# A change to a kernel

A Trainium2 kernel in raw Bass. Each change is traced through the code before it is run; then its result is given, and at the end why.

## The inputs

The reference program's inputs, by name, type and shape:

~~~text
x: float32 [1, 256, 512]
ctx_2048: float32 [1, 4096, 512]
L0_xattn_wq: float32 [512, 2048]
L0_xattn_wk: float32 [512, 512]
L0_xattn_wv: float32 [512, 512]
L0_xattn_wo: float32 [2048, 512]
L0_xattn_wk_ctx: float32 [512, 512]
L0_xattn_wv_ctx: float32 [512, 512]
L0_xattn_q_norm_w: float32 [128]
L0_xattn_k_norm_w: float32 [128]
L0_attn_W_in: float32 [2320, 512]
L0_attn_conv_w: float32 [1280, 4]
L0_attn_conv_b: float32 [1280]
L0_attn_dt_bias: float32 [16]
L0_attn_A_log: float32 [16]
L0_attn_D: float32 [16]
L0_attn_norm_weight: float32 [1024]
L0_attn_W_out: float32 [512, 1024]
L0_ffn_gate_w: float32 [512, 32]
L0_ffn_wg: float32 [32, 512, 192]
L0_ffn_wu: float32 [32, 512, 192]
L0_ffn_wd: float32 [32, 192, 512]
L0_ffn_sg: float32 [512, 384]
L0_ffn_su: float32 [512, 384]
L0_ffn_sd: float32 [384, 512]
~~~

## The kernel

This version passes the check below. Parts that the changes do not touch are left out, as marked.

~~~python
import numpy as np
import concourse.bass as bass
from concourse import mybir
F32 = mybir.dt.float32
F32R = mybir.dt.float32r
ALU = mybir.AluOpType
ACT = mybir.ActivationFunctionType
AX = mybir.AxisListType.X
P = 128
L, DM = 256, 512
TT = L // P
KD = DM // P
TC = 4096
NT = TC // P
NH, NKV, HD = 16, 4, 128
H2 = HD // 2
REP = NH // NKV
TK = TC + L
KTILES = TK // P
NPAIR = KTILES // 2
CH = 512
NCHK = TC // CH + 1
SCALE = 1.0 / float(np.sqrt(HD))
BATCH = 256
NBATCH = TC // BATCH
BT = BATCH // P
NCR = 3
PIECE = 1024
NPIECE = -(-TK // PIECE)
MASKED = -3.0e38
NW = 6
NSTEP = NW * TT
FIRST_OWN = 2
NPT = 4
NEXP = 4
EXP_STEP = 1024
LAG = 3
INVERT_AT, SPREAD_AT = 6, 12
WO_FROM = 4
WO_HEADS = 4
DI, NS, MH, MP = 1024, 128, 16, 64
DX = DI + 2 * NS
DCONV = 4
PAD = DCONV - 1
NCT = DX // P
PAIRS = (8, 0, 2, 4, 6)
NE, FE, TOPK, FS = 32, 192, 6, 384
NFS = FS // P
NFT = NFS + NE * FE // P
NRAW, NHL = 5, 5
DOWN_LAG = 2
PRODUCTS = ((0, 0), (0, 1), (1, 0))
SCORES_AT = (2, 1, 2, 1, 1, 2, 1, 1, 2, 1, 1, 2, 1, 1, 1, 0, 0)
EXPS_AT = (1, 0, 1, 1, 0, 1, 0, 1, 0, 1, 0, 1, 1, 1, 0, 1, 0)
LATE_CHUNKS = (NCHK - 3, NCHK - 2)
EARLY_CHUNKS = tuple(c for c in range(NCHK) if c not in LATE_CHUNKS)
class Region:
    def __init__(self, nc, base, size):
        self.nc, self.base, self.size, self.used = nc, base, size, 0
    def take(self, name, shape, dtype=F32, parts=P):
        n = 4 * int(np.prod(shape))
        n = (n + 31) // 32 * 32
        assert self.used + n <= self.size, (name, self.used, n, self.size)
        t = self.nc.alloc_sbuf_tensor_at(name, [parts, *shape], dtype, offset=self.base + self.used)
        self.used += n
        return t
    def again(self):
        return Region(self.nc, self.base, self.size)
class Port:
    def __init__(self, e):
        self.e = e
        self.seen = {}
    def wait_ge(self, sem, value):
        if self.seen.get(sem.name, 0) < value:
            self.seen[sem.name] = value
            self.e.wait_ge(sem, value)
class Plan:
    def __init__(self):
# ... lines 79 to 86 left out
        waiting = []
        for i, c in enumerate(EARLY_CHUNKS):
            self.add(0, 0, c, (0, 2, 6, 7)[i % 4])
        self.first = list(range(len(self.chunks)))
# ... lines 91 to 94 left out
        for qt in range(2):
# ... lines 96 to 119 left out
    def next_bank(self):
        self.turn += 1
        return (self.turn - 1) % 3
    def add(self, h, qt, c, bank=None):
        bank = self.next_bank() if bank is None else bank
        n = len(self.chunks)
        self.chunks.append((h, qt, c, bank))
        self.number[h, qt, c] = n
        self.bank_history[bank].append(("chunk", n))
        return n
    def part(self, h, qt, i):
        n = len(self.parts)
        self.parts.append((h, qt, i))
        self.part_number[h, qt, i] = n
        return n
    def before(self, bank, what):
        k = self.bank_history[bank].index(what)
        return self.bank_history[bank][k - 1] if k else None
    def last_chunk(self, h):
        return max(self.number[h, qt, c] for qt in range(2) for c in range(NCHK))
    def part_of(self, kt):
        return min(kt * P // EXP_STEP, NEXP - 1)
def heads(ap):
    return ap.rearrange("p (h d) -> p h d", h=4)
def per_head(ap, n=HD):
    return ap.unsqueeze(2).to_broadcast([P, 4, n])
def build_program(nc, t):
    from contextlib import ExitStack
    ctx = ExitStack()
    with ctx:
        def sem(name):
            return ctx.enter_context(nc.semaphore(name))
        plan = Plan()
        base = (nc.sbuf_base + 31) // 32 * 32
        sizes = dict(keep=12288, k=34816, v=34816, spare=16096, s01=34816, s23=34816, pt=12288, q=32768)
        region, at = {}, base
        for name, size in sizes.items():
            region[name] = Region(nc, at, size)
            at += size
        assert at <= nc.sbuf_usable_end, (at, nc.sbuf_usable_end)
        bank = [ctx.enter_context(nc.psum_tensor(f"bank{i}", [P, 512], F32)) for i in range(8)]
        k_spill = nc.dram_tensor("k_spill", (NKV, 2, HD, TK), F32).ap()
        v_spill = nc.dram_tensor("v_spill", (NKV, 2, P, KTILES, HD), F32).ap()
        keep = region["keep"]
        x_sb = keep.take("x_sb", [TT, DM])
        ident = keep.take("ident", [P])
        ones = keep.take("ones", [P])
        upto = keep.take("upto", [P])
        causal = keep.take("causal", [3 * P])
        power = keep.take("power", [P])
        stats = keep.take("stats", [TT, 6])
        moments = keep.take("moments", [TT, 2])
        shifted = keep.take("shifted", [TT, 1])
        rstd = keep.take("rstd", [TT, 1])
        conv_w = keep.take("conv_w", [NCT, DCONV])
        conv_b = keep.take("conv_b", [NCT])
        nw = keep.take("nw", [DI // P])
        dt_bias = keep.take("dt_bias", [MH])
        a_log = keep.take("a_log", [MH])
        d_all = keep.take("d_all", [MH])
        ea = keep.take("ea", [MH])
        gate_w = keep.take("gate_w", [KD, NE])
        front = Region(nc, region["k"].base, region["k"].size + region["v"].size)
        xn = Region(nc, front.base, 4096).take("xn", [TT, DM])
        squares = [front.take(f"squares{i}", [512]) for i in range(2)]
        normed = [front.take(f"normed{i}", [512]) for i in range(2)]
        turned = [front.take(f"turned{i}", [512]) for i in range(2)]
        w_raw = front.take("w_raw", [KD, 512])
        w_hl = [front.take(f"w_hl{i}", [2, KD, 512], F32R) for i in range(2)]
        xnT = front.take("xnT", [2, KD, L], F32R)
        rope_raw = front.take("rope_raw", [TT, 2, HD])
        w_norm = front.take("w_norm", [2, HD])
        rope = front.take("rope", [TT, 2, 2, HD])
        ssq = [front.take(f"ssq{i}", [4]) for i in range(2)]
        rs = [front.take(f"rs{i}", [4]) for i in range(2)]
        back = Region(nc, region["spare"].base, region["spare"].size + 2 * 34816 + region["pt"].size)
        w_ctx = [back.take("w_ctx_hi", [KD, 2, 512], F32R), back.take("w_ctx_lo", [KD, 2, 512], F32R)]
        ctx_raw = [back.take(f"ctx_raw{i}", [BT, KD, P]) for i in range(NCR)]
        ctx_hl = [back.take(f"ctx_hl{i}", [2, KD, P], F32R) for i in range(2)]
        k_sq = [back.take(f"k_sq{i}", [512]) for i in range(2)]
        k_normed = [back.take(f"k_normed{i}", [512]) for i in range(2)]
        k_ssq = [back.take(f"k_ssq{i}", [4]) for i in range(2)]
        k_rs = [back.take(f"k_rs{i}", [4]) for i in range(2)]
        k_w = back.take("k_w", [1])
        w_ctx_raw = Region(nc, back.base + back.used, 16384).take("w_ctx_raw", [KD, 2, 512])
        k_stage = [back.take(f"k_stage{i}", [NKV, 2, BATCH], F32R) for i in range(2)]
        v_stage = [back.take(f"v_stage{i}", [NKV, 2, BT, HD], F32R) for i in range(2)]
        qreg = region["q"]
        qT = [qreg.take("qT_hi", [NH, L], F32R), qreg.take("qT_lo", [NH, L], F32R)]
        late = [Region(nc, qreg.base + j * 4 * NH * L + 4 * (NH // 2) * L, 4 * (NH // 2) * L) for j in range(2)]
        k_self = [late[0].take(f"k_self{j}", [NKV, L], F32R) for j in range(2)]
        v_self = [late[1].take(f"v_self{j}", [TT, DM], F32R) for j in range(2)]
        kT = Region(nc, region["k"].base, 34816).take("kT", [2, TK], F32R)
        vN = Region(nc, region["v"].base, 34816).take("vN", [2, KTILES, HD], F32R)
        s_buf = [region["s01"].take(f"scores{i}", [TK]) for i in range(2)] + [region["s23"].take(f"scores{i}", [TK]) for i in range(2, 4)]
        sp_ = region["spare"]
        pT = [[reg.take(f"pT_hi{i}", [512], F32R), reg.take(f"pT_lo{i}", [512], F32R)] for i, reg in enumerate([region["pt"]] * 3 + [sp_])]
        chunk_max = [sp_.take(f"chunk_max{i}", [NCHK]) for i in range(4)]
        row_max = [sp_.take(f"row_max{i}", [1]) for i in range(4)]
        neg_max = [sp_.take(f"neg_max{i}", [1]) for i in range(4)]
        sums = [sp_.take(f"sums{i}", [2, NEXP]) for i in range(2)]
        den = [sp_.take(f"den{i}", [2, 1]) for i in range(2)]
        rden = [sp_.take(f"rden{i}", [2, 1]) for i in range(2)]
        diag = [sp_.take(f"diag{i}", [2, P]) for i in range(2)]
        rden_all = [sp_.take(f"rden_all{i}", [2 * P]) for i in range(2)]
        outT = [Region(nc, region["q"].base + 16384 * j, 16384).take(f"outT{j}", [NH, L], F32R) for j in range(2)]
        head_out = [sp_.take(f"head_out{i}", [L]) for i in range(2)]
        wo_sb = Region(nc, region["k"].base, 34816).take("wo_sb", [NH, DM])
        wo_lo = Region(nc, region["k"].base, 34816).take("wo_lo", [NH, DM], F32R)
        wo_hi = Region(nc, region["s01"].base, 34816).take("wo_hi", [NH, DM], F32R)
        w_xb = sp_.take("w_xb", [KD, 2 * NS + MH])
        m23 = region["s23"].again()
        uT = m23.take("uT", [KD, L])
        un = Region(nc, m23.base + 14464, 4096).take("un", [TT, DM])
        w_in = region["v"].again()
        w_z = w_in.take("w_z", [KD, DI])
        w_xa = w_in.take("w_xa", [KD, DI])
        x_pad = m23.take("x_pad", [NCT, PAD + L])
        xc = m23.take("xc", [NCT, L])
        gate = m23.take("gate", [TT, DI])
        mv = region["s01"].again()
        w_out = mv.take("w_out", [DI // P, DM])
        decays = [mv.take(f"decays{i}", [MH, P]) for i in range(2)]
        mp = region["pt"].again()
        xdt = [mp.take(f"xdt{i}", [MH, MP]) for i in range(2)]
        state = mp.take("state", [DI])
        y = Region(nc, region["q"].base + 24576, 8192).take("y", [TT, DI])
        xD = Region(nc, region["v"].base + 24576, 8192).take("xD", [TT, DI])
        xds = Region(nc, region["k"].base + 5 * 6144, 4096).take("xds", [DI])
        ms = Region(nc, region["v"].base + 32768, 2048)
        conv_acc = [(ms if i < 2 else mv).take(f"conv_acc{i}", [L]) for i in range(4)]
        dtb = [keep.take(f"dt{i}", [TT, MH]) for i in range(9)]
        cs = keep.take("cs", [TT, MH])
        ecs = keep.take("ecs", [MH])
        dec0 = keep.take("dec0", [MH])
        g_m = [keep.take(f"g_m{i}", [P]) for i in range(2)]
        b_nat = keep.take("b_nat", [NS])
        junk = Region(nc, m23.base, 4096).take("junk", [DI])
        yT = Region(nc, m23.base + 4096, 8192).take("yT", [DI // P, L])
        ysum = keep.take("ysum", [TT, 1])
        yrs = keep.take("yrs", [TT, 1])
        rr = region["k"].again()
        e_raw = [rr.take(f"e_raw{i}", [3, 512]) for i in range(NRAW)]
        hq, hs = region["q"].again(), Region(nc, region["v"].base, 24576)
        fs = Region(nc, region["spare"].base, region["spare"].size)
        e_hl = [reg.take(f"e_hl{i}", [2, 3, 512], F32R) for i, reg in enumerate([hq, hq, hs, hs, fs])]
        over_xc = Region(nc, m23.base + 14464, 10240)
        fn = over_xc.take("fn", [TT, DM])
# ... lines 268 to 271 left out
        flat_c = [over_yT.take(f"flat_c{i}", [4 * L], parts=1) for i in range(2)]
        comb = region["s01"].again().take("comb", [NE, L])
        fp = region["pt"].again()
        hid = [[fp.take(f"hid{i}_{j}", [L]) for j in range(2)] for i in range(2)]
        act_hl = [[fp.take(f"act{i}_{j}", [L], F32R) for j in range(2)] for i in range(3)]
# ... lines 277 to 286 left out
        first_in = [sem(f"in_first_then_e{s}") for s in range(BT)]
        ctx_in = [sem(f"in_ctx_then_e{i}") for i in range(NCR)]
        x_in, sides_in, w_raw_in = sem("in_x"), sem("in_sides"), sem("in_w_raw")
        k_out, v_out = [sem(f"out_k{i}") for i in range(2)], [sem(f"out_v{i}") for i in range(2)]
# ... lines 291 to 294 left out
        e_in, flat_in = ctx_in + first_in, [sem(f"in_flat{i}") for i in range(2)]
        ctx_total = [16 * (NBATCH // NCR)] * NCR + [16] * BT
        out_sent = sem("out_x")
        wc_hi, wc_lo, ctx_hi, ctx_lo, ctx_proj = sem("wc_hi"), sem("wc_lo"), sem("ctx_hi"), sem("ctx_lo"), sem("ctx_proj")
# ... lines 299 to 316 left out
        def own_index(n):
            return n if n < TT else n - TT
        def step_of(i):
            return divmod(i - FIRST_OWN, 2)
        def ctx_arrived(b):
            return ctx_in[b % NCR], 16 * (b // NCR + (1 if b % NCR else 0))
        def expert_parts(j):
            f0 = (j - NFS) * P
            return (f0 // FE, (f0 + H2) // FE)
        def mults(j):
            return sum(1 if len(set(expert_parts(i))) == 1 else 2 for i in range(NFS, j + 1))
        def wait_bank_after(port, b, what):
            prev = plan.before(b, what) if what else plan.bank_history[b][-1]
            if prev is None:
                port.wait_ge(*{0: (kn_done, NT - 1), 1: (kn_done, NT), 2: (v_lo, NT - 1), 6: (own_nm, NSTEP - TT), 7: (own_lo, NSTEP - TT)}[b])
            elif prev[0] == "chunk":
                port.wait_ge(maxed, prev[1] + 1)
            else:
                port.wait_ge(rden_done, prev[1] + 1)
        H15 = NH - 1
        BANK_X = {(0, 0): 2, (0, 1): 5, (1, 0): 7, (1, 1): 4}
        BANK_DEC = {(0, 0): (1, 3), (0, 1): (4, 6), (1, 0): (5, 1), (1, 1): (7, 0)}
        BANK_Y = {(0, 0): 3, (0, 1): 6, (1, 0): 6, (1, 1): 7}
        NUM = {(0, 0): 0, (0, 1): 1, (1, 0): 2, (1, 1): 3}
        v_, ex_, den2_, s_, s2_, ac_, rl_, dt_, dA_ = (d[:, :, :] for d in dtb)
        def pe_program(e):
            pe = Port(e)
            def three(dst, lhs, rhs, first=True, last=True):
                for m, (a, w) in enumerate(PRODUCTS):
                    done = e.matmul(dst, lhs(a), rhs(w), start=first and m == 0, stop=last and m == 2)
                return done
            def turn_rows(n, tt, src):
                b = 6 + tt
                for k in range(KD):
                    done = e.transpose(bank[b][:, k * P:(k + 1) * P], src[:, tt, k * P:(k + 1) * P], ident[:, :])
                done.then_inc(ln_turned, 1)
            def project(i):
# ... lines 354 to 357 left out
                for k in range(KD):
                    for n, (a, w) in enumerate(PRODUCTS):
                        pe.wait_ge((wc_hi, wc_lo)[w], k + 1)
                        pe.wait_ge((ctx_hi, ctx_lo)[a], i + 1)
# ... lines 362 to 365 left out
            def turn(i):
                z, tb = i % 2, 4 + i % 2
                pe.wait_ge(kn_done, i + 1)
                if i >= 2:
                    pe.wait_ge(ks_lo, i - 1)
                for g in range(NKV):
                    done = e.transpose(bank[tb][:, g * P:(g + 1) * P], k_normed[z][:, g * HD:(g + 1) * HD], ident[:, :])
                done.then_inc(k_turned, 1)
            def own_project(n):
# ... lines 375 to 386 left out
            def own_turn(n):
                if n // TT == 1:
                    return
                m, z = own_index(n), n % 2
                pe.wait_ge(own_rot, 4 * (m + 1))
                if m >= 1:
                    pe.wait_ge(own_lo, m)
                for h in range(4):
                    done = e.transpose(bank[7][:, h * P:(h + 1) * P], normed[z][:, h * HD:(h + 1) * HD], ident[:, :])
                done.then_inc(own_turned, 1)
            for i in range(NT):
                project(i)
                if i == 1:
                    pe.wait_ge(consts, 8)
                    for tt in range(TT):
                        pe.wait_ge(ln_out, tt + 1)
                        turn_rows(tt, tt, xn)
                if i >= 1:
                    turn(i - 1)
                n, half = step_of(i)
                if 1 <= n <= NSTEP and half == 0:
                    own_turn(n - 1)
                if 0 <= n < NSTEP and half == 0:
                    own_project(n)
            def score(s):
                h, qt, c, b = plan.chunks[s]
                g, lo = h // REP, c * CH
                n = CH if c < NCHK - 1 else L
                pe.wait_ge(k_in[c // 2], 16 * (g + 1))
                if g == 0 and c // 2 == NPIECE - 2:
                    pe.wait_ge(k_tail, 1)
                pe.wait_ge(own_lo, NSTEP - TT)
                wait_bank_after(pe, b, ("chunk", s))
                three(bank[b][:, 0:n], lambda a: qT[a][:, h, qt * P:(qt + 1) * P], lambda w: kT[:, w, lo:lo + n]).then_inc(scored, 1)
            def turn_weights(h, kk):
                n, z = h * NPAIR + kk, h % 2
                tb = (3, 4, 7)[n % 3]
                if n >= 3:
                    pe.wait_ge(p_lo, n - 2)
                elif n == 0:
                    pe.wait_ge(v_lo, NT)
                elif n == 1:
                    pe.wait_ge(ks_lo, NT - 1)
                else:
                    pe.wait_ge(maxed, plan.first[3] + 1)
                for i, (kt, qt) in enumerate([(kt, qt) for kt in (2 * kk, 2 * kk + 1) for qt in range(2)]):
                    pe.wait_ge(expd, plan.part_number[h, qt, plan.part_of(kt)] + 1)
                    done = e.transpose(bank[tb][:, i * P:(i + 1) * P], s_buf[2 * z + qt][:, kt * P:(kt + 1) * P], ident[:, :])
                done.then_inc(pturned, 1)
            def weigh(n):
                h, kk = divmod(n, NPAIR)
                g, z = h // REP, h % 2
                ring = pT[n % NPT]
                pe.wait_ge(p_lo, n + 1)
                pe.wait_ge(v_in[kk // 4], 16 * (g + 1))
                if kk == 0:
                    if h == 0:
                        pe.wait_ge(ks_lo, NT)
                    elif h == 1:
                        pe.wait_ge(maxed, plan.first[6] + 1)
                    else:
                        pe.wait_ge(ho, h - 1)
                for i, kt in enumerate((2 * kk, 2 * kk + 1)):
                    done = three(bank[5 + z][:, 0:L], lambda v: vN[:, v, kt, :], lambda p: ring[p][:, i * L:(i + 1) * L],
                                 kt == 0, kt == KTILES - 1)
                done.then_inc(pv, 1)
            def spread_sums(h):
                b = plan.spread_bank[h]
                pe.wait_ge(inv, 4 * (h + 1))
                wait_bank_after(pe, b, ("spread", h))
                e.matmul(bank[b][:, 0:L], ones[:, :], diag[h % 2][:, :, :].rearrange("p a b -> p (a b)"), start=True, stop=True).then_inc(spread, 1)
            for s in plan.first:
                score(s)
            turn(NT - 1)
            for s in plan.second + plan.third + plan.ahead:
                score(s)
            for h in range(NH):
                for kk in range(NPAIR):
                    turn_weights(h, kk)
                    for s in plan.in_step[h, kk]:
                        score(s)
                    n = h * NPAIR + kk
                    if n >= LAG:
# ... lines 470 to 474 left out
            for tt in range(TT):
                wait_bank_after(pe, tt, None)
                for h in range(NH):
# ... lines 478 to 482 left out
                    pe.wait_ge(oT_lo, h + 1)
                    for m, (a, w) in enumerate([(0, wo_hi), (0, wo_lo), (1, wo_hi)]):
                        done = e.matmul(bank[tt][:, :], outT[a][:, h, tt * P:(tt + 1) * P], w[:, h, :],
                                        start=h == 0 and m == 0, stop=h == NH - 1 and m == 2)
                done.then_inc(wo_done, 1)
            def project_z(tt, c):
                b = (3, 4)[c]
                pe.wait_ge(uT_done, tt + 1)
                pe.wait_ge(w_z_in, 16)
                if tt:
                    pe.wait_ge(gated_z, c + 1)
                else:
                    pe.wait_ge(p_lo, NH * NPAIR)
                for k in range(KD):
                    done = e.matmul(bank[b][:, :], uT[:, k, tt * P:(tt + 1) * P], w_z[:, k, c * 512:(c + 1) * 512], start=k == 0, stop=k == KD - 1)
                done.then_inc(zp, 1)
# ... lines 499 to 508 left out
            done.then_inc(dt_mm, 1)
            for n, lo in enumerate(PAIRS):
                b = n % 3
                if lo == 8:
# ... lines 513 to 536 left out
            pe.wait_ge(xpad_done, 4)
            e.transpose(bank[0][:, 0:P], xc[:, 8, 0:P], ident[:, :]).then_inc(gm_bt, 1)
            def x_rows(tt, c, bank_sem, bank_count):
                b, span = BANK_X[tt, c], slice(tt * P, (tt + 1) * P)
                pe.wait_ge(xc_done, 6 + 4 * c)
                pe.wait_ge(bank_sem, bank_count)
                for i in range(4):
                    done = e.transpose(bank[b][:, i * P:(i + 1) * P], xc[:, 4 * c + i, span], ident[:, :])
                done.then_inc(xt, 1)
            def decay_rows(tt, c, q, bank_sem, bank_count):
                b, h0 = BANK_DEC[tt, c][q], 8 * c + 4 * q
                pe.wait_ge(dtc, 18)
                pe.wait_ge(bank_sem, bank_count)
                for i in range(4):
                    done = e.matmul(bank[b][:, i * P:(i + 1) * P], dtb[8][:, tt, h0 + i:h0 + i + 1].to_broadcast([P, P]), upto[:, :], start=True, stop=True)
                done.then_inc(drow, 1)
            def y_rows(tt, c, bank_sem, bank_count):
                b = BANK_Y[tt, c]
                pe.wait_ge(dmask, NUM[tt, c] + 1)
                pe.wait_ge(xr, 2 * NUM[tt, c] + 1)
                pe.wait_ge(bank_sem, bank_count)
                for i in range(8):
                    h = 8 * c + i
                    done = e.matmul(bank[b][:, i * MP:(i + 1) * MP], decays[tt][:, h, :], xdt[tt][:, h, :], start=True, stop=True)
                done.then_inc(ydiag, 1)
# ... lines 562 to 588 left out
            def turn_y(tt, c, bank_sem, bank_count):
                b = ((1, 3), (0, 2))[tt][c]
                pe.wait_ge(yrow, 2 * NUM[tt, c] + 2)
                pe.wait_ge(bank_sem, bank_count)
                for i in range(4):
                    done = e.transpose(bank[b][:, i * P:(i + 1) * P], y[:, tt, (4 * c + i) * P:(4 * c + i + 1) * P], ident[:, :])
                done.then_inc(y_turned, 1)
            def project_y(tt, half):
                b = 4 + tt
                pe.wait_ge(yT_done, 2 * tt + half + 1)
                for k in range(4 * half, 4 * half + 4):
                    done = e.matmul(bank[b][:, :], yT[:, k, tt * P:(tt + 1) * P], w_out[:, k, :], start=k == 0, stop=k == DI // P - 1)
                if half:
                    done.then_inc(yp, 1)
            def route_logits(tt):
                pe.wait_ge(fT_l, 2 * tt + 2)
                pe.wait_ge(small_in, 112)
                pe.wait_ge(yT_done, 2)
                for k in range(KD):
                    done = e.matmul(bank[3][:, tt * NE:(tt + 1) * NE], fT[:, k, tt * P:(tt + 1) * P], gate_w[:, k, :], start=k == 0, stop=k == KD - 1)
                done.then_inc(rl_ct, 1)
# ... lines 610 to 630 left out
            def up(j):
                b, w = j % 3, e_hl[j % NHL]
                pe.wait_ge(e_lo, j + 1)
                pe.wait_ge(fT_l, 4)
                if j >= 3:
                    pe.wait_ge(prod, j - 2)
                else:
                    pe.wait_ge(yT_done, 4)
                for m in range(2):
                    for k in range(KD):
                        done = three(bank[b][:, m * L:(m + 1) * L], lambda a: w[:, a, m, k * P:(k + 1) * P], lambda x: fT_hl[x][:, k, :], k == 0, k == KD - 1)
                done.then_inc(upped, 1)
            def down(j):
                w = e_hl[j % NHL]
                pe.wait_ge(act_lo, j + 1)
                if j == 0:
                    pe.wait_ge(x2, 2)
                for tt in range(TT):
                    done = three(bank[4 + tt][:, :], lambda a: act_hl[j % 3][a][:, tt * P:(tt + 1) * P], lambda d: w[:, d, 2, :], j == 0, j == NFT - 1)
                done.then_inc(downed, 1)
            for j in range(NFT):
                up(j)
                if j == 0:
                    pe.wait_ge(topk, 18)
                    pe.wait_ge(fT_l, 2)
                    for tt in range(TT):
                        done = e.transpose(bank[6][0:NE, tt * P:(tt + 1) * P], cw[:, tt, :], ident[:, :])
                    done.then_inc(rl_ct, 1)
                if j >= DOWN_LAG:
# ... lines 660 to 662 left out
        def dve_program(e):
            dve = Port(e)
            def layernorm(n, tt, write_to):
                e.bn_stats(stats[:, tt, :], x_sb[:, tt, :]).then_inc(ln_stat, 1)
                dve.wait_ge(ln_stat, 3 * n + 1)
                e.bn_aggr(moments[:, tt, :], stats[:, tt, :]).then_inc(ln_stat, 1)
                dve.wait_ge(ln_stat, 3 * n + 2)
                e.tensor_scalar(shifted[:, tt, :], moments[:, tt, 1:2], 1e-5, None, ALU.add).then_inc(ln_stat, 1)
                dve.wait_ge(ln_rstd, n + 1)
                e.tensor_scalar(write_to[:, tt, :], x_sb[:, tt, :], moments[:, tt, 0:1], rstd[:, tt, :], ALU.subtract, ALU.mult).then_inc(ln_out, 1)
            def rest_of_k(i):
                slot, s, tb = (i // BT) % 2, i % BT, 4 + i % 2
                dve.wait_ge(ks_hi, i + 1)
                hi_at, lo_at = (k_stage[slot][:, :, j, s * P:(s + 1) * P] for j in range(2))
                e.scalar_tensor_tensor(out=lo_at, in0=bank[tb][:, :].rearrange("p (g t) -> p g t", g=NKV), scalar=k_w[:, 0:1], in1=hi_at,
                                       op0=ALU.mult, op1=ALU.subtract).then_inc(ks_lo, 1)
            def after(i):
                z, slot, s = i % 2, (i // BT) % 2, i % BT
                dve.wait_ge(ksq_done, i + 1)
                e.reduce_sum(k_ssq[z][:, :], heads(k_sq[z][:, :]), AX).then_inc(kssq_done, 1)
                dve.wait_ge(kssq_done, 2 * i + 1)
                e.tensor_scalar(k_ssq[z][:, :], k_ssq[z][:, :], 1.0 / HD, 1e-6, ALU.mult, ALU.add).then_inc(kssq_done, 1)
                dve.wait_ge(v_hi, i + 1)
                e.tensor_tensor(v_stage[slot][:, :, 1, s, :], bank[2 + z][:, :].rearrange("p (g d) -> p g d", g=NKV), v_stage[slot][:, :, 0, s, :],
                                ALU.subtract).then_inc(v_lo, 1)
                dve.wait_ge(krs_done, i + 1)
                e.tensor_tensor(heads(k_normed[z][:, :]), heads(bank[z][:, :]), per_head(k_rs[z][:, :]), ALU.mult).then_inc(kn_done, 1)
            def split_w(c):
                if c < NW:
                    z = c % 2
                    dve.wait_ge(w_hi, c + 1)
                    e.tensor_tensor(w_hl[z][:, 1], w_raw[:, :, :], w_hl[z][:, 0], ALU.subtract).then_inc(w_lo, 1)
            def own_split(n):
                if n // TT == 1:
                    return
                c, tt, m = n // TT, n % TT, own_index(n)
                to = slice(tt * P, (tt + 1) * P)
                src = bank[7][:, :].rearrange("p (h t) -> p h t", h=4)
                hi, lo = (k_self[0][:, :, to], k_self[1][:, :, to]) if c == 0 else (qT[j][:, 4 * (c - 2):4 * (c - 1), to] for j in range(2))
                dve.wait_ge(own_hi, m + 1)
                e.tensor_tensor(lo, src, hi, ALU.subtract).then_inc(own_lo, 1)
# ... lines 704 to 750 left out
            def evict(s):
# ... lines 752 to 762 left out
                if c < NCHK - 1:
                    e.tensor_scalar(s_buf[row][:, lo:lo + CH], bank[b][:, 0:CH], 1.0, None, ALU.mult, ALU.max,
                                    accum_out=chunk_max[row][:, c:c + 1]).then_inc(maxed, 1)
                else:
                    e.tensor_tensor_reduce(out=s_buf[row][:, lo:lo + L], in0=bank[b][:, 0:L], in1=causal[:, (1 - qt) * P:(3 - qt) * P], scale=1.0,
                                           scalar=MASKED, op0=ALU.add, op1=ALU.max, accum_out=chunk_max[row][:, c:c + 1]).then_inc(maxed, 1)
            def maximum(h, qt):
                row, m = 2 * (h % 2) + qt, 2 * h + qt
                dve.wait_ge(maxed, max(plan.number[h, qt, c] for c in range(NCHK)) + 1)
                e.reduce_max(row_max[row][:, :], chunk_max[row][:, :], AX).then_inc(nmax, 1)
                dve.wait_ge(nmax, 2 * m + 1)
                e.tensor_scalar(neg_max[row][:, :], row_max[row][:, :], -SCALE, None, ALU.mult).then_inc(nmax, 1)
            def invert_sums(h):
                z = h % 2
                dve.wait_ge(expd, max(plan.part_number[h, qt, NEXP - 1] for qt in range(2)) + 1)
                e.reduce_sum(den[z][:, :, 0], sums[z][:, :, :], AX).then_inc(inv, 1)
                dve.wait_ge(inv, 4 * h + 1)
                e.reciprocal(rden[z][:, :, 0], den[z][:, :, 0]).then_inc(inv, 1)
                dve.wait_ge(inv, 4 * h + 2)
                for qt in range(2):
                    e.tensor_scalar(diag[z][:, qt, :], ident[:, :], rden[z][:, qt, 0:1], None, ALU.mult).then_inc(inv, 1)
            def finish_head(h):
                z = h % 2
                dve.wait_ge(rden_done, h + 1)
                dve.wait_ge(pv, (h + 1) * NPAIR)
                if h >= 2:
                    dve.wait_ge(oT_lo, h - 1)
                e.tensor_tensor(head_out[z][:, :], bank[5 + z][:, 0:L], rden_all[z][:, :], ALU.mult).then_inc(ho, 1)
            def rest_of_wo(i):
                if i % 2 == 0:
                    dve.wait_ge(wo_hi_done, i + 1)
                    e.tensor_tensor(wo_lo[:, i, :], wo_sb[:, i, :], wo_hi[:, i, :], ALU.subtract).then_inc(wo_lo_d, 1)
# ... lines 795 to 805 left out
            for h in range(NH):
                for kk in range(NPAIR):
# ... lines 808 to 810 left out
                    dve.wait_ge(p_hi, n + 1)
                    tb, ring = (3, 4, 7)[n % 3], pT[n % NPT]
                    e.tensor_tensor(ring[1][:, :], bank[tb][:, :], ring[0][:, :], ALU.subtract).then_inc(p_lo, 1)
                    for s in plan.in_step[h, kk]:
                        evict(s)
# ... lines 816 to 836 left out
            def softplus_steps():
# ... lines 838 to 846 left out
                yield e.tensor_scalar(ac_, s2_, 1.0 / 17, None, ALU.mult).then_inc(dtc, 1)
                for n, q in enumerate(range(15, 2, -2)):
                    dve.wait_ge(dtc, 7 + n)
                    yield e.scalar_tensor_tensor(out=ac_, in0=ac_, scalar=1.0 / q, in1=s2_, op0=ALU.add, op1=ALU.mult).then_inc(dtc, 1)
# ... lines 851 to 858 left out
            softplus = softplus_steps()
            for n, lo in enumerate(PAIRS):
                dve.wait_ge(xpad_done, n + 1)
                dve.wait_ge(pads_w_out, 1)
# ... lines 863 to 882 left out
            def x_rows(tt, c):
                b, hh, cc = BANK_X[tt, c], slice(8 * c, 8 * c + 8), slice(c * 512, (c + 1) * 512)
                src = bank[b][:, :].rearrange("p (h d) -> p h d", h=8)
                dve.wait_ge(xt, NUM[tt, c] + 1)
                dve.wait_ge(dtc, 17)
                e.tensor_tensor(xdt[tt][:, hh, :], src, dtb[7][:, tt, hh].unsqueeze(2).to_broadcast([P, 8, MP]), ALU.mult).then_inc(xr, 1)
                dve.wait_ge(xp, 5)
                e.tensor_tensor(xD[:, tt, cc].rearrange("p (h d) -> p h d", h=8), src, d_all[:, hh].unsqueeze(2).to_broadcast([P, 8, MP]),
                                ALU.mult).then_inc(xr, 1)
            def decay_rows(tt, c):
                b, h0 = BANK_DEC[tt, c][0], 8 * c
                dve.wait_ge(drow, 2 * NUM[tt, c] + 1)
                dve.wait_ge(cs_done, 1)
                for i in range(4):
                    done = e.tensor_scalar(decays[tt][:, h0 + i, :], bank[b][:, i * P:(i + 1) * P], cs[:, tt, h0 + i:h0 + i + 1], 0.0, ALU.subtract, ALU.min)
                done.then_inc(dsub_d, 1)
            def mask_rows(tt, c):
                hh = slice(8 * c, 8 * c + 8)
                dve.wait_ge(dec_e, 2 * NUM[tt, c] + 2)
                dve.wait_ge(gq, tt + 1)
                e.tensor_tensor(decays[tt][:, hh, :], decays[tt][:, hh, :], g_m[tt][:, :].unsqueeze(1).to_broadcast([P, 8, P]), ALU.mult).then_inc(dmask, 1)
            def y_rows(tt, c):
                b, cc, n = BANK_Y[tt, c], slice(c * 512, (c + 1) * 512), NUM[tt, c]
                dve.wait_ge(ydiag, n + 1)
                if tt:
                    dve.wait_ge(xD1, c + 1)
                else:
                    dve.wait_ge(xr, 2 * n + 2)
                e.tensor_tensor(y[:, tt, cc], bank[b][:, :], xD[:, tt, cc], ALU.add).then_inc(yrow, 1)
                dve.wait_ge(yrow, 2 * n + 1)
                dve.wait_ge(gated_z, 2 * tt + 2)
                e.tensor_tensor(y[:, tt, cc], y[:, tt, cc], gate[:, tt, cc], ALU.mult).then_inc(yrow, 1)
            def turn_y(tt):
                for c in range(2):
                    b = ((1, 3), (0, 2))[tt][c]
                    dve.wait_ge(y_turned, 2 * tt + c + 1)
                    dve.wait_ge(xc_done, 10)
                    e.tensor_copy(yT[:, 4 * c:4 * c + 4, tt * P:(tt + 1) * P], bank[b][:, :].rearrange("p (k t) -> p k t", k=4)).then_inc(yT_done, 1)
            def scale_of_y(tt):
                dve.wait_ge(ysq_done, tt + 1)
                e.tensor_scalar(ysum[:, tt, :], ysum[:, tt, :], 1.0 / DI, 1e-5, ALU.mult, ALU.add).then_inc(ys2, 1)
            def second_sum(tt):
                dve.wait_ge(yp, tt + 1)
                dve.wait_ge(yrs_done, tt + 1)
                e.scalar_tensor_tensor(out=x_sb[:, tt, :], in0=bank[4 + tt][:, :], scalar=yrs[:, tt, :], in1=x_sb[:, tt, :],
                                       op0=ALU.mult, op1=ALU.add).then_inc(x2, 1)
# ... lines 929 to 961 left out
            def rest_of_e(j):
                src, dst = e_raw[j % NRAW], e_hl[j % NHL]
                dve.wait_ge(e_hi, j + 1)
                e.tensor_tensor(dst[:, 1], src[:, :, :], dst[:, 0], ALU.subtract).then_inc(e_lo, 1)
            def tokens_turned(tt):
                src = bank[6 + tt][:, :].rearrange("p (k t) -> p k t", k=KD)
                sl = slice(tt * P, (tt + 1) * P)
                dve.wait_ge(fT_h, tt + 1)
                e.tensor_tensor(fT_hl[1][:, :, sl], src, fT_hl[0][:, :, sl], ALU.subtract).then_inc(fT_l, 1)
                e.tensor_copy(fT[:, :, sl], src).then_inc(fT_l, 1)
# ... lines 972 to 1026 left out
        def act_program(e):
            act = Port(e)
            def split_ctx(i):
                b, s, z = i // BT, i % BT, i % 2
                if b == 0:
                    act.wait_ge(first_in[s], 16)
                else:
                    act.wait_ge(*ctx_arrived(b))
                if i >= 2:
                    act.wait_ge(ctx_proj, i - 1)
                e.copy(ctx_hl[z][:, 0], ctx_raw[b % NCR][:, s]).then_inc(ctx_hi, 1)
            def main_of_k(i):
                b, s, tb = i // BT, i % BT, 4 + i % 2
                slot = b % 2
                act.wait_ge(k_turned, i + 1)
                act.wait_ge(sides_in, 64)
                if b >= 2:
                    act.wait_ge(k_out[slot], 16 * (b // 2))
                e.activation(k_stage[slot][:, :, 0, s * P:(s + 1) * P], bank[tb][:, :].rearrange("p (g t) -> p g t", g=NKV), ACT.Copy,
                             scale=k_w[:, 0:1]).then_inc(ks_hi, 1)
            def after(i):
                b, s, z = i // BT, i % BT, i % 2
                slot = b % 2
                act.wait_ge(ctx_proj, i + 1)
                if i >= 2:
                    act.wait_ge(k_turned, i - 1)
                e.activation(k_sq[z][:, :], bank[z][:, :], ACT.Square).then_inc(ksq_done, 1)
                if b >= 2:
                    act.wait_ge(v_out[slot], 16 * (b // 2))
                elif i == 0:
                    act.wait_ge(wc_lo, KD)
                e.copy(v_stage[slot][:, :, 0, s, :], bank[2 + z][:, :].rearrange("p (g d) -> p g d", g=NKV)).then_inc(v_hi, 1)
            def split_w(c):
                if c < NW:
                    act.wait_ge(w_raw_in, 16 * (c + 1))
                    if c >= 2:
                        act.wait_ge(own_proj, TT * (c - 1))
                    e.copy(w_hl[c % 2][:, 0], w_raw[:, :, :]).then_inc(w_hi, 1)
            def own_split(n):
                if n // TT == 1:
                    return
                c, tt, m = n // TT, n % TT, own_index(n)
                to = slice(tt * P, (tt + 1) * P)
                act.wait_ge(own_turned, m + 1)
                if 4 * (c - 2) >= NH // 2:
                    act.wait_ge(self_out, 96)
                hi = k_self[0][:, :, to] if c == 0 else qT[0][:, 4 * (c - 2):4 * (c - 1), to]
                e.copy(hi, bank[7][:, :].rearrange("p (h t) -> p h t", h=4)).then_inc(own_hi, 1)
            def own_rotate(n):
                c, tt, z = n // TT, n % TT, n % 2
                act.wait_ge(own_proj, n + 1)
                if c == 1:
                    e.copy(v_self[0][:, tt, :], bank[6][:, :]).then_inc(vself_hi, 1)
                    return
                m = own_index(n)
                if m >= 2:
                    act.wait_ge(own_turned, m - 1)
                e.activation(squares[z][:, :], bank[6][:, :], ACT.Square).then_inc(own_sq, 1)
# ... lines 1085 to 1113 left out
            def exponential(p):
                h, qt, i = plan.parts[p]
                row, z = 2 * (h % 2) + qt, h % 2
                lo, hi = i * EXP_STEP, (i + 1) * EXP_STEP if i < NEXP - 1 else TK
                act.wait_ge(nmax, 2 * (2 * h + qt) + 2)
                if h >= 2:
                    act.wait_ge(ho, h - 1)
                e.activation(s_buf[row][:, lo:hi], s_buf[row][:, lo:hi], ACT.Exp, bias=neg_max[row][:, 0:1], scale=SCALE,
                             accum_out=sums[z][:, qt, i:i + 1]).then_inc(expd, 1)
            def finish_head(h):
                act.wait_ge(ho, h + 1)
                act.wait_ge(scored, plan.last_chunk(h) + 1)
                e.copy(outT[0][:, h, :], head_out[h % 2][:, :]).then_inc(oT_hi, 1)
            def main_of_wo(i):
                act.wait_ge(wo_in[i // WO_HEADS], 32)
                act.wait_ge(pturned, H15 * NPAIR)
                e.copy(wo_hi[:, i, :], wo_sb[:, i, :]).then_inc(wo_hi_done, 1)
            for p in plan.parts_before:
                exponential(p)
            for h in range(NH):
                z = h % 2
                for kk in range(NPAIR):
                    n = h * NPAIR + kk
                    if h == H15 and kk >= WO_FROM:
                        main_of_wo(kk - WO_FROM)
                    tb, ring = (3, 4, 7)[n % 3], pT[n % NPT]
                    act.wait_ge(pturned, n + 1)
                    if n >= NPT:
                        act.wait_ge(pv, n - NPT + 1)
                    else:
                        for slot in range(2):
                            act.wait_ge(k_out[slot], 16 * NBATCH // 2)
                            act.wait_ge(v_out[slot], 16 * NBATCH // 2)
                    e.copy(ring[0][:, :], bank[tb][:, :]).then_inc(p_hi, 1)
                    for p in plan.parts_in_step[h, kk]:
                        exponential(p)
# ... lines 1150 to 1166 left out
            def gate_z(tt, c):
                act.wait_ge(zp, 2 * tt + c + 1)
                e.activation(gate[:, tt, c * 512:(c + 1) * 512], bank[(3, 4)[c]][:, :], ACT.Silu).then_inc(gated_z, 1)
            gate_z(0, 0)
            gate_z(0, 1)
            for n, lo in enumerate(PAIRS):
                act.wait_ge(xp, n + 1)
                e.copy(x_pad[:, lo:lo + 2, PAD:], bank[n % 3][:, :].rearrange("p (c t) -> p c t", c=2)).then_inc(xpad_done, 1)
# ... lines 1175 to 1197 left out
            def scale_of_y(tt):
                act.wait_ge(yrow, 4 * tt + 4)
                act.wait_ge(zp, 4)
                act.wait_ge(xp, 5)
                e.activation(junk[:, :], y[:, tt, :], ACT.Square, accum_out=ysum[:, tt, :]).then_inc(ysq_done, 1)
# ... lines 1203 to 1211 left out
            def main_of_e(j):
                act.wait_ge(e_in[j % NRAW], ctx_total[j % NRAW] + 16 * (j // NRAW + 1))
                if j >= NHL:
                    act.wait_ge(downed, j - NHL + 1)
                e.copy(e_hl[j % NHL][:, 0], e_raw[j % NRAW][:, :, :]).then_inc(e_hi, 1)
            def tokens_turned(tt):
                sl = slice(tt * P, (tt + 1) * P)
                act.wait_ge(ln_turned, 5 + tt)
                act.wait_ge(yrow, 8)
                e.copy(fT_hl[0][:, :, sl], bank[6 + tt][:, :].rearrange("p (k t) -> p k t", k=KD)).then_inc(fT_h, 1)
# ... lines 1222 to 1239 left out
        def pool_program(e):
            pool = Port(e)
            e.memset(ident[:, :], 0.0).then_inc(consts, 1)
            e.memset(ones[:, :], 1.0).then_inc(consts, 1)
            e.memset(causal[:, 0:2 * P], 0.0).then_inc(consts, 1)
            e.memset(causal[:, 2 * P:], MASKED).then_inc(consts, 1)
            e.memset(power[:, :], -0.5).then_inc(consts, 1)
            pool.wait_ge(consts, 5)
            e.affine_select(out=ident[:, :], in_=ident[:, :], compare_op=ALU.not_equal, fill=1.0, base=0, pattern=[[-1, P]],
                            channel_multiplier=1).then_inc(consts, 1)
            e.affine_select(out=upto[:, :], in_=ones[:, :], compare_op=ALU.is_ge, fill=0.0, base=0, pattern=[[1, P]],
# ... lines 1251 to 1254 left out
            def inverse_std(n, tt):
                pool.wait_ge(ln_stat, 3 * n + 3)
                e.tensor_tensor(rstd[:, tt, :], shifted[:, tt, :], power[:, 0:1], ALU.pow).then_inc(ln_rstd, 1)
            def split_ctx(i):
                b, s, z = i // BT, i % BT, i % 2
                pool.wait_ge(ctx_hi, i + 1)
                e.tensor_tensor(ctx_hl[z][:, 1], ctx_raw[b % NCR][:, s], ctx_hl[z][:, 0], ALU.subtract).then_inc(ctx_lo, 1)
            def rope_tables(i):
                j = 1 - i
                w = w_norm[:, j, :]
                pool.wait_ge(sides_in, 64)
                for tt in range(TT):
                    e.tensor_tensor(rope[:, tt, j, 0, :], rope_raw[:, tt, 0, :], w, ALU.mult).then_inc(rope_done, 1)
                    for a, b in ((0, H2), (H2, 0)):
                        e.tensor_tensor(rope[:, tt, j, 1, a:a + H2], rope_raw[:, tt, 1, a:a + H2], w[:, b:b + H2], ALU.mult).then_inc(rope_done, 1)
# ... lines 1270 to 1286 left out
            def finish_head(h):
                pool.wait_ge(oT_hi, h + 1)
                e.tensor_tensor(outT[1][:, h, :], head_out[h % 2][:, :], outT[0][:, h, :], ALU.subtract).then_inc(oT_lo, 1)
            def rest_of_wo(i):
                if i % 2:
                    pool.wait_ge(wo_hi_done, i + 1)
                    e.tensor_tensor(wo_lo[:, i, :], wo_sb[:, i, :], wo_hi[:, i, :], ALU.subtract).then_inc(wo_lo_p, 1)
# ... lines 1294 to 1321 left out
            for j in range(NFT):
                if j >= NFS:
# ... lines 1324 to 1331 left out
                    else:
                        pool.wait_ge(comb_done, min(j, NE // 4))
                        for i, (p0, ex) in enumerate(((0, ex0), (H2, ex1))):
                            if mults(j) - 2 + i:
                                pool.wait_ge(weighted, mults(j) - 2 + i)
# ... lines 1337 to 1344 left out
        def sp_program(e):
            sp = Port(e)
            def load_ctx(b):
                if b < NBATCH:
                    if b >= NCR:
                        sp.wait_ge(ctx_lo, BT * (b - NCR + 1))
                    e.dma_start(ctx_raw[b % NCR][:, :, :, :], t["ctx"][:, b * BT:(b + 1) * BT]).then_inc(ctx_in[b % NCR], 16)
            def load_w(c):
                if c < NW:
                    if c:
                        sp.wait_ge(w_lo, c)
                    e.dma_start(w_raw[:, :, :], t["w_qkv"][:, c]).then_inc(w_raw_in, 16)
            def spill(b):
                slot = b % 2
                sp.wait_ge(ks_lo, BT * (b + 1))
                e.dma_start(k_spill[:, :, :, b * BATCH:(b + 1) * BATCH].rearrange("g l p t -> p g l t"),
                            k_stage[slot][:, :, :, :].bitcast(F32)).then_inc(k_out[slot], 16)
                sp.wait_ge(v_lo, BT * (b + 1))
                e.dma_start(v_spill[:, :, :, b * BT:(b + 1) * BT, :].rearrange("g l p t d -> p g l (t d)"),
                            v_stage[slot][:, :, :, :, :].bitcast(F32).rearrange("p g l t d -> p g l (t d)")).then_inc(v_out[slot], 16)
            def spill_self():
                sp.wait_ge(own_lo, TT)
                sp.wait_ge(vself_lo, TT)
                for j in range(2):
                    e.dma_start(k_spill[:, j, :, TC:TK].rearrange("g p t -> p g t"), k_self[j][:, :, :].bitcast(F32)).then_inc(self_out, 16)
                    for tt in range(TT):
                        e.dma_start(v_spill[:, j, :, NBATCH * BT + tt, :].rearrange("g p d -> p g d"),
                                    v_self[j][:, tt, :].bitcast(F32).rearrange("p (g d) -> p g d", g=NKV)).then_inc(self_out, 16)
            def load_k(g, i, lo=None, hi=None):
                lo, hi = lo or i * PIECE, hi or min((i + 1) * PIECE, TK)
                e.dma_start(kT[:, :, lo:hi].bitcast(F32), k_spill[g][:, :, lo:hi].rearrange("l p t -> p l t")).then_inc(k_in[i], 16)
            def load_v(g, i):
                lo, hi = i * PIECE // P, min((i + 1) * PIECE, TK) // P
                e.dma_start(vN[:, :, lo:hi, :].bitcast(F32).rearrange("p l t d -> p l (t d)"),
                            v_spill[g][:, :, lo:hi, :].rearrange("l p t d -> p l (t d)")).then_inc(v_in[i], 16)
            def wait_spilled(out, i):
                if i == NPIECE - 1:
                    sp.wait_ge(self_out, 96)
                else:
                    for slot in range(2):
                        sp.wait_ge(out[slot], 16 * (i + 1) * PIECE // BATCH // 2)
            e.dma_start(w_ctx_raw[:, 0], t["w_ctx"][:, 0]).then_inc(w_ctx_in[0], 16)
            e.dma_start(ctx_raw[0][:, 0], t["ctx"][:, 0]).then_inc(first_in[0], 16)
            for k in range(1, KD):
                e.dma_start(w_ctx_raw[:, k], t["w_ctx"][:, k]).then_inc(w_ctx_in[k], 16)
            e.dma_start(ctx_raw[0][:, 1], t["ctx"][:, 1]).then_inc(first_in[1], 16)
            e.dma_start(x_sb[:, :, :], t["x"]).then_inc(x_in, 16)
            e.dma_start(rope_raw[:, :, :, :], t["rope"]).then_inc(sides_in, 16)
            e.dma_start(w_norm[:, 0, :], t["q_norm_w"].partition_broadcast(P)).then_inc(sides_in, 16)
            e.dma_start(w_norm[:, 1, :], t["k_norm_w"].partition_broadcast(P)).then_inc(sides_in, 16)
            e.dma_start(k_w[:, :], t["k_norm_w"].rearrange("(p a) -> p a", a=1)).then_inc(sides_in, 16)
            load_w(0)
            for b in range(1, NCR):
                load_ctx(b)
            for i in range(NT):
                if (i + 1) % BT == BT - 1 and i + 1 < NT:
                    load_ctx((i + 1) // BT + NCR)
                if i >= 1 and (i - 1) % BT == BT - 1:
                    spill((i - 1) // BT)
                if i == 0:
                    load_w(1)
                n, half = step_of(i)
                if half == 1 and n % TT == 0 and n >= 0:
                    load_w(n // TT + 2)
                if n == 2 * TT and half == 0:
                    spill_self()
                if n == NSTEP:
                    sp.wait_ge(own_lo, NSTEP - TT)
                    for p in ((0, 1), (2, NPIECE - 1))[half]:
                        wait_spilled(k_out, p)
                        load_k(0, p)
            sp.wait_ge(own_lo, NSTEP - TT)
            sp.wait_ge(k_out[0], 16 * (NBATCH // 2))
            sp.wait_ge(k_out[1], 16 * (NBATCH // 2 - 1))
            load_k(0, NPIECE - 2, (NPIECE - 2) * PIECE, TC - BATCH)
            spill(NBATCH - 1)
            for p in (0, 1, 2, NPIECE - 1, NPIECE - 2):
                wait_spilled(v_out, p)
                load_v(0, p)
            for h in range(NH):
                for kk in range(NPAIR):
                    for s in plan.in_step[h, kk]:
                        h1, qt, c, _ = plan.chunks[s]
                        g = h1 // REP
                        if h1 % REP == REP - 1 and qt == 1 and g + 1 < NKV and (c % 2 == 1 or c == NCHK - 1):
                            sp.wait_ge(scored, s + 1)
                            if g == 0:
                                wait_spilled(k_out, c // 2)
                            load_k(g + 1, c // 2)
# ... lines 1434 to 1457 left out
            def load_e(j):
                if j < NFT:
                    if j >= NRAW:
                        sp.wait_ge(e_lo, j - NRAW + 1)
                    e.dma_start(e_raw[j % NRAW][:, :, :], t["experts"][j]).then_inc(e_in[j % NRAW], 16)
            def fetch_weights(q):
                if q < NE // 4:
                    sp.wait_ge(topk, 19)
                    if q >= 2:
                        sp.wait_ge(comb_done, q - 1)
                    e.dma_start(flat_c[q % 2][0:1, :].rearrange("o (e t) -> o e t", e=4), cT[4 * q:4 * q + 4, :]).then_inc(flat_in[q % 2], 16)
# ... lines 1469 to 1490 left out
        def _(e):
            pe_program(e)
        @block.vector
        def _(e):
            dve_program(e)
        @block.scalar
        def _(e):
            act_program(e)
        @block.gpsimd
        def _(e):
            pool_program(e)
        @block.sync
        def _(e):
            sp_program(e)
def laid_out(i):
    def tiles(w):
        return w.reshape(-1, P, w.shape[-1]).transpose(1, 0, 2)
# ... lines 1508 to 1523 left out
    def hidden(shared, experts):
        w = np.concatenate([shared[:, :], experts.transpose(1, 0, 2).reshape(DM, NE * FE)], 1)
        return w.reshape(KD, P, NFT, P).transpose(2, 1, 0, 3).reshape(NFT, P, 512)
# ... lines 1527 to 1534 left out
def kernel(**inputs):
# ... lines 1536 to 1540 left out
    for name, a in laid_out({k: np.asarray(v) for k, v in inputs.items()}).items():
        arrays[f"in_{name}"] = a
        tensors[name] = nc.dram_tensor(f"in_{name}", a.shape, _mybir.dt.from_np(a.dtype), kind="ExternalInput").ap()
    tensors["out"] = nc.dram_tensor("out_x", (P, TT, DM), F32, kind="ExternalOutput").ap()
# ... lines 1545 to 1549 left out
~~~

## The check

Each version is built for the chip and then run in the instruction-level simulator with its race detector on. The run must end, and the outputs must be finite and agree with the reference within bounds. A version can fail by a data race, a semaphore race, a deadlock, NaN or inf, wrong values, a read of memory that it has not written, or a refusal by the build. The simulator fills memory that was never written with NaN and refuses most reads of bytes that still belong to an earlier tile.

## Change 1, to the kernel above

~~~diff
--- before.py
+++ after.py
@@ -162,6 +162,7 @@
         v_spill = nc.dram_tensor("v_spill", (NKV, 2, P, KTILES, HD), F32).ap()
         keep = region["keep"]
         x_sb = keep.take("x_sb", [TT, DM])
+        ident_at = keep.base + keep.used
         ident = keep.take("ident", [P])
         ones = keep.take("ones", [P])
         upto = keep.take("upto", [P])
@@ -213,6 +214,8 @@
         vN = Region(nc, region["v"].base, 34816).take("vN", [2, KTILES, HD], F32R)
         s_buf = [region["s01"].take(f"scores{i}", [TK]) for i in range(2)] + [region["s23"].take(f"scores{i}", [TK]) for i in range(2, 4)]
         sp_ = region["spare"]
+        s_turn = [region[r].again().take(f"scores_turn{i}", [2, TK], F32R) for i, r in enumerate(("s01", "s23"))]
+        ident_turn = nc.alloc_sbuf_tensor_at("ident_turn", [P, P], F32R, offset=ident_at)
         pT = [[reg.take(f"pT_hi{i}", [512], F32R), reg.take(f"pT_lo{i}", [512], F32R)] for i, reg in enumerate([region["pt"]] * 3 + [sp_])]
         chunk_max = [sp_.take(f"chunk_max{i}", [NCHK]) for i in range(4)]
         row_max = [sp_.take(f"row_max{i}", [1]) for i in range(4)]
@@ -431,7 +434,7 @@
                     pe.wait_ge(maxed, plan.first[3] + 1)
                 for i, (kt, qt) in enumerate([(kt, qt) for kt in (2 * kk, 2 * kk + 1) for qt in range(2)]):
                     pe.wait_ge(expd, plan.part_number[h, qt, plan.part_of(kt)] + 1)
-                    done = e.transpose(bank[tb][:, i * P:(i + 1) * P], s_buf[2 * z + qt][:, kt * P:(kt + 1) * P], ident[:, :])
+                    done = e.transpose(bank[tb][:, i * P:(i + 1) * P].bitcast(F32R), s_turn[z][:, qt, kt * P:(kt + 1) * P], ident_turn[:, :])
                 done.then_inc(pturned, 1)
             def weigh(n):
                 h, kk = divmod(n, NPAIR)
~~~

### Trace

1. Hunks in order.
 - Hunk 1: `ident_at = keep.base + keep.used`, taken after `x_sb` and before `ident`; no allocation.
 - Hunk 2: `s_turn`, two F32R tensors `[128, 2, TK]`, on fresh copies of regions s01 and s23; `ident_turn`, `[P, P]` F32R at `ident_at`.
 - Hunk 3: the transpose in `turn_weights` reads `s_turn[z][:, qt, ...]` and `ident_turn`, and writes banks 3, 4, 7 through `.bitcast(F32R)`. No semaphore, wait or loop changes.

2. Does `ident_turn` cover the bytes of `ident`? `x_sb` is [2, 512]: 1024 elements, 4096 bytes, a multiple of 32. So `ident_at` is `keep.base + 4096`. `ident = keep.take("ident", [P])` starts there and is [128, 128] F32, 512 bytes per partition. `ident_turn` is [128, 128] with 4-byte elements. The ranges are identical, and `ones` starts after both.

3. Do the score addresses match? TK = 4096 + 256 = 4352, so one row set is 17408 bytes, divisible by 32. `scores0` is at s01+0 and `scores1` at s01+17408; `scores2` and `scores3` repeat this in s23. `s_turn[0]` is [2, 4352], 34816 bytes, exactly the region. Since `again()` returns a Region with `used` 0, `take` asserts 34816 <= 34816 and passes. The original regions' counters do not move.
 - Head 0, z=0, qt=1: old `s_buf[1]` at 17408; new `s_turn[0][:, 1]` at 17408.
 - Head 7, z=1, qt=0: old `s_buf[2]` at s23+0; new `s_turn[1][:, 0]` at s23+0.
 - Last trip, h=15, kk=16: kt=33, slice 4224:4352, inside 4352.

4. Who writes these bytes, as nothing writes under the new names? `exponential` writes `s_buf[row][:, lo:hi]` on ScalarE and increments `expd`. The PE waits `pe.wait_ge(expd, plan.part_number[h, qt, plan.part_of(kt)] + 1)` before each transpose. For kt=0, `part_of` is 0; for kt=7 it is 0 and for kt=8 it is 1; for kt=33, min(4224 // 1024, 3) = 3, whose part runs to TK. Each tile is therefore written before it is read. `ident` is written by GpSimd with `consts` increments; the PE passes `pe.wait_ge(consts, 8)` at i == 1, before any `turn_weights`. If `consts` counts the select that fills `ident`, which is its sixth increment, 8 covers it. The bytes are initialised, so a NaN-filled read does not arise.

5. Can a later write overtake the new read? `evict` for head h+2 writes the same row. Its waits lie in left-out lines. The read is at the same addresses, by the same instruction position, completing with the same `done.then_inc(pturned, 1)`. Matmuls complete in program order by the Trainium skill's TensorE page, so the last transpose's increment covers all four. No wait has been removed, so a faster transpose does not loosen the protection.

6. Are the operands legal? Input and identity are both F32R in SBUF; output is F32R in PSUM, 4 bytes, 128 columns in one bank, starting at multiples of 512 bytes. The Trainium skill's PSUM page says that transposes write the input dtype uncast, which fits the bitcast output. Both 128-row operands start at partition 0. The half-word pairing warning is for 1- and 2-byte elements, so it does not apply.

7. May the builder refuse F32R data whose writer produced F32? `kT` and `vN` are F32R, but are filled by DMA through `.bitcast(F32)` and then feed matmuls, so an F32 view of F32R bytes occurs already. There, however, the values were rounded when `k_stage`, `v_stage`, `k_self` and `v_self` were written. Here ScalarE writes unrounded F32 under another name. A producer check keyed on tensors would see no writer of `s_turn`; the Trainium skill does not say whether such a check exists. This remains a risk.

8. Are the values kept? The ring split needs full F32: ScalarE copies `bank[tb][:, :]` to F32R `ring[0]`, then VectorE subtracts for `ring[1]`. If the transpose moves bits unaltered, both are unchanged. If it ran as a rounding float32r product, `ring[1]` would be near zero and the weights would carry only the high part. "Uncast" points to movement of bits. Identity entries 0 and 1 are exact either way.

9. PSUM consumers read the bank as F32, so the bytes match. The next transposes into it still wait `p_lo` at n-2, three banks deep: n=3 waits for 1 and returns to bank 3. The later matmuls printed for banks 3 and 4 open with `start` true on k == 0, so written-bits left behind do not matter.

10. Weighing: address, order and shape close. The riskiest access is the F32R read of unrounded exponentials; its order is closed by the `expd` wait, its precision by the uncast transpose. What remains is a builder refusal first, rounded values second. The forecast is a pass.

Verdict before the run: it passes the check (chance of passing: 70 in 100).

### Result

The version read memory that it had not written, or went out of bounds.

~~~text
RuntimeError: Attempt to read data for sbuf tensor ident_turn_120 (id: 77) accessed memory that's potentially conflicting with
  - ident_50 (line 64, 
~~~

## Trying a fix

The message says that a read through `ident_turn_120` touches memory conflicting with `ident_50`; id 77 and line 64 are the message's own labels, and its remainder is cut. `ident_turn` occupies exactly the 512 bytes per partition of `ident`, which GpSimd fills under the name `ident`. Nothing ever writes `ident_turn`, so by the check those bytes belong to another tensor. Step 4 showed initialised addresses and overlooked ownership. The `ident_turn` allocation and its use in `turn_weights` set this off. With `s_turn` too, `exponential` writes `s_buf`, while the transpose reads the other name, but the message does not name that read. The repair can read the written tensors themselves as F32R. A bitcast at the transpose does this without moving bytes or altering the F32 users.

~~~diff
--- before.py
+++ after.py
@@ -163,5 +163,4 @@
         keep = region["keep"]
         x_sb = keep.take("x_sb", [TT, DM])
-        ident_at = keep.base + keep.used
         ident = keep.take("ident", [P])
         ones = keep.take("ones", [P])
@@ -215,6 +214,4 @@
         s_buf = [region["s01"].take(f"scores{i}", [TK]) for i in range(2)] + [region["s23"].take(f"scores{i}", [TK]) for i in range(2, 4)]
         sp_ = region["spare"]
-        s_turn = [region[r].again().take(f"scores_turn{i}", [2, TK], F32R) for i, r in enumerate(("s01", "s23"))]
-        ident_turn = nc.alloc_sbuf_tensor_at("ident_turn", [P, P], F32R, offset=ident_at)
         pT = [[reg.take(f"pT_hi{i}", [512], F32R), reg.take(f"pT_lo{i}", [512], F32R)] for i, reg in enumerate([region["pt"]] * 3 + [sp_])]
         chunk_max = [sp_.take(f"chunk_max{i}", [NCHK]) for i in range(4)]
@@ -435,5 +432,5 @@
                 for i, (kt, qt) in enumerate([(kt, qt) for kt in (2 * kk, 2 * kk + 1) for qt in range(2)]):
                     pe.wait_ge(expd, plan.part_number[h, qt, plan.part_of(kt)] + 1)
-                    done = e.transpose(bank[tb][:, i * P:(i + 1) * P].bitcast(F32R), s_turn[z][:, qt, kt * P:(kt + 1) * P], ident_turn[:, :])
+                    done = e.transpose(bank[tb][:, i * P:(i + 1) * P].bitcast(F32R), s_buf[2 * z + qt][:, kt * P:(kt + 1) * P].bitcast(F32R), ident[:, :].bitcast(F32R))
                 done.then_inc(pturned, 1)
             def weigh(n):
~~~

Both operands now name the tensors that GpSimd and ScalarE wrote, so the ownership refusal should go for the identity. Addresses, waits and space stay as before. The new risk is that the build can now connect each F32R read with a producer that wrote plain F32, and may demand a rounded one. Rounding inside the transpose would also cost the low part. Uncast movement makes passing more likely than not. Chance of passing: 69 in 100.

The patched version was refused by the build.

~~~text
DOES NOT COMPILE: [INTERNAL_ERROR] [NCC_INLA001] Unhandled exception with message: === BIR verification failed ===
Reason: Instruction output is consumed by FP32r matmult I-1634 but is not rounded to FP32r
Instruction: I-12416
Opcode: TensorScalarAffineSelect
Instruction Source: (TensorScalarAffineSelect: I-12416)Source Kernel "kernel:"File "kernel.py",line 1248
Output index: 0
Argument AP:
Access Pattern: [[128,128],[1,128]]
Offset: 0
Memory Location: {ident_50}@SB<0,20608>(128x512)#Internal DebugInfo: <ident_50||[128, 128]>
[cut]
~~~

### A second try, on top of the first

The run shows the ownership cause untested: the bitcasts made producers visible, and the build refused before any simulation. The message, cut at its end, says that I-12416, a TensorScalarAffineSelect on `ident_50`, is consumed by FP32r matmult I-1634 without being rounded. That is GpSimd's `affine_select`, which writes `ident` as F32; change 1's F32R transpose sets the demand. The score operand has the same slip: `exponential` writes F32 into `s_buf`, and `evict` writes F32 to those bytes earlier. Whether the verifier counts `evict`, since overwritten, is unshown. The producers must write F32R, as `main_of_k` already does. Zeros and ones stay exact; weights and scores lose low bits, so `ring[1]` is likely almost zero. The memset before the select was not named and stays.

~~~diff
--- before.py
+++ after.py
@@ -762,8 +762,8 @@
                     dve.wait_ge(pturned, (h - 1) * NPAIR)
                 if c < NCHK - 1:
-                    e.tensor_scalar(s_buf[row][:, lo:lo + CH], bank[b][:, 0:CH], 1.0, None, ALU.mult, ALU.max,
+                    e.tensor_scalar(s_buf[row][:, lo:lo + CH].bitcast(F32R), bank[b][:, 0:CH], 1.0, None, ALU.mult, ALU.max,
                                     accum_out=chunk_max[row][:, c:c + 1]).then_inc(maxed, 1)
                 else:
-                    e.tensor_tensor_reduce(out=s_buf[row][:, lo:lo + L], in0=bank[b][:, 0:L], in1=causal[:, (1 - qt) * P:(3 - qt) * P], scale=1.0,
+                    e.tensor_tensor_reduce(out=s_buf[row][:, lo:lo + L].bitcast(F32R), in0=bank[b][:, 0:L], in1=causal[:, (1 - qt) * P:(3 - qt) * P], scale=1.0,
                                            scalar=MASKED, op0=ALU.add, op1=ALU.max, accum_out=chunk_max[row][:, c:c + 1]).then_inc(maxed, 1)
             def maximum(h, qt):
@@ -1119,5 +1119,5 @@
                 if h >= 2:
                     act.wait_ge(ho, h - 1)
-                e.activation(s_buf[row][:, lo:hi], s_buf[row][:, lo:hi], ACT.Exp, bias=neg_max[row][:, 0:1], scale=SCALE,
+                e.activation(s_buf[row][:, lo:hi].bitcast(F32R), s_buf[row][:, lo:hi], ACT.Exp, bias=neg_max[row][:, 0:1], scale=SCALE,
                              accum_out=sums[z][:, qt, i:i + 1]).then_inc(expd, 1)
             def finish_head(h):
@@ -1246,5 +1246,5 @@
             e.memset(power[:, :], -0.5).then_inc(consts, 1)
             pool.wait_ge(consts, 5)
-            e.affine_select(out=ident[:, :], in_=ident[:, :], compare_op=ALU.not_equal, fill=1.0, base=0, pattern=[[-1, P]],
+            e.affine_select(out=ident[:, :].bitcast(F32R), in_=ident[:, :], compare_op=ALU.not_equal, fill=1.0, base=0, pattern=[[-1, P]],
                             channel_multiplier=1).then_inc(consts, 1)
             e.affine_select(out=upto[:, :], in_=ones[:, :], compare_op=ALU.is_ge, fill=0.0, base=0, pattern=[[1, P]],
~~~

Every printed compute write that an F32R transpose consumes, apart from the unreported memset, now rounds, so the verifier's demand should be met. No address, count or wait moves. Rounding costs accuracy in scores and weights, which the sum over 4352 keys should dilute, but the bounds are not printed. An engine may also refuse an F32R output on a select or a reduction, and the verifier may still name the memset. Passing is about even. Chance of passing: 52 in 100.

The patched version passed the check.

The patch passes build and simulation, but was not run on a chip. It cures both faults: reads name the written tensors, and their producers round. The F32R transposes remain. It gives up low bits: `evict` now rounds the scores, and `exponential` now rounds the weights before `ring[0]` is split off, so `ring[1]` and its product in `weigh` should contribute little and could be reconsidered. The printed refusal names only the select on `ident`: the rounding in `exponential` follows from the rule that it states, while no run tested the `evict` rounding alone, so its need is not proven.

## Why change 1 failed

The rule comes from the stated check, which "refuses most reads of bytes that still belong to an earlier tile"; the simulator applies it by tensor name. Before the change, the transposes in `turn_weights` read `s_buf` and `ident`, the names that had been written.

The aliases also hid a second fault from the build: the output that an FP32r matmult consumes must be rounded to FP32r by its producer (the DMAs into `kT` and `vN` and the memset of `ident` were let through here), and a transpose counts as one. Plain F32 transposes made no such demand.

Only the checker objects to the read through the alias: the two ranges are equal, and `consts` orders the write before it, so a chip would find the bytes of `ident` there.

The trace in hindsight. Step 4 went wrong. It set down that "nothing writes under the new names", then closed with "The bytes are initialised, so a NaN-filled read does not arise". That tests only for unwritten memory; the other half of the stated check, bytes still belonging to an earlier tile, was not tried. Step 2 had already shown the two ranges identical.

Step 7 suspected a producer check, and the first try's refusal proved that one exists. The aliased version had passed the build, so the second names kept the unrounded writers from it. The comparison with `kT` and `vN` does not reach ownership: their DMAs write through `.bitcast(F32)` on `kT` and `vN` themselves, so the later reads use the name that was written. `wo_lo` likewise overlaps `wo_sb` but is written as `wo_lo` before its matmul reads it.

Step 6 tested dtype, bank and alignment, but not whether the producers round. Step 8's hope of keeping full F32 through the transpose stays untested: the patched version rounds the exponentials first, and the bounds of the check still hold.

Step 9 is loose: the printed `decay_rows` and `y_rows` matmuls use `start=True` every time, and `down` starts on `j == 0`. Its conclusion stands.

Step 10 inherits the gap of step 4: its list of what remains, a builder refusal and rounded values, leaves out the ownership refusal that stopped the run. It also calls precision closed, which step 8 had left as an if.

To carry over. When a change allocates a second tensor over live bytes, for a new dtype or otherwise, check that the bytes read through the new name were written through it first. In this simulator, equal addresses and a semaphore on the old name's writer do not make most such reads legal. When the new dtype is F32R, check also that the engine instruction producing the operand rounds to it, and what the lost low bits were for.
